# A change to a kernel

A Trainium2 kernel in raw Bass. Each change is traced through the code before it is run; then its result is given, and at the end why.

## The inputs

From the reference program:

~~~python
kernel_name = 'mk_flamingo_gated_d2_seqx_r2_7758e7'
~~~

The reference program's inputs, by name, type and shape:

~~~text
x: float32 [2, 2048, 512]
ctx_1024: float32 [2, 154, 512]
mask_BxS2_ik0: int32 [2, 154]
g_xattn: float32 [2]
g_ffn: float32 [2]
L0_xattn_Wq: float32 [512, 512]
L0_xattn_bq: float32 [512]
L0_xattn_Wk: float32 [512, 512]
L0_xattn_bk: float32 [512]
L0_xattn_Wv: float32 [512, 512]
L0_xattn_bv: float32 [512]
L0_xattn_Wo: float32 [512, 512]
L0_xattn_bo: float32 [512]
L0_ffn_W: float32 [8, 512, 512]
L0_ffn_b: float32 [8, 512]
L0_ffn_logits: float32 [8]
L0_ffn_u: float32 [8]
L1_xattn_Wq: float32 [512, 512]
L1_xattn_bq: float32 [512]
L1_xattn_Wk: float32 [512, 512]
L1_xattn_bk: float32 [512]
L1_xattn_Wv: float32 [512, 512]
L1_xattn_bv: float32 [512]
L1_xattn_Wo: float32 [512, 512]
L1_xattn_bo: float32 [512]
L1_ffn_w1: float32 [2048, 512]
L1_ffn_b1: float32 [2048]
L1_ffn_w2: float32 [512, 2048]
L1_ffn_b2: float32 [512]
~~~

## The kernel

This version passes the check below. Parts that the changes do not touch are left out, as marked.

~~~python
from contextlib import ExitStack
import numpy as np
import concourse.bass as bass
from concourse import mybir
FP32 = mybir.dt.float32
FP32R = mybir.dt.float32r
BF16 = mybir.dt.bfloat16
I32 = mybir.dt.int32
U32 = mybir.dt.uint32
ALU = mybir.AluOpType
ACT = mybir.ActivationFunctionType
AX = mybir.AxisListType
P = 128
B, S, D = 2, 2048, 512
KEYS = 154
HEADS = 16
HD = D // HEADS
F = 2048
OPS = 8
LAYERS = 2
CH = D // P
HPG = P // HD
TOK = 512
SUB = TOK // P
TILES = B * S // P
STEPS_B = S // TOK
STEPS = B * STEPS_B
# ... lines 28 to 30 left out
FC = F // P
# ... lines 32 to 35 left out
Q_EPS = 1e-8
MAGIC = 12582912.0
CREDIT = 1
# ... lines 39 to 42 left out
DRAIN = {16: [("Q", 2)], 17: [("Q", 3)], 19: [("PV", 3)], 20: [("WO", 0)], 21: [("WO", 1)], 22: [("WO", 2)],
         23: [("WO", 3)]}
OF_BEFORE = (("Q", 2), ("Q", 3), ("PV", 3), ("WO", 0), ("WO", 1), ("WO", 2), ("WO", 3))
OF_NEXT = (("XT", 0), ("XT", 1), ("XT", 2), ("XT", 3), ("Q", 0), ("Q", 1))
def select(table, leave_out):
    events, uses, his = {}, 0, 0
    for k in sorted(table):
        events[k] = []
        for kind, i in table[k]:
            if (kind, i) not in leave_out:
                events[k].append((kind, i, uses, his))
                uses, his = uses + 1, his + (kind != "WO")
    return events, uses, his
EVENTS = {"first": select(WINDOW, OF_BEFORE),
          "full": select(WINDOW, ()),
          "last": select(WINDOW, OF_NEXT),
          "drain": select(DRAIN, ()),
          "end": select(DRAIN, (("Q", 2), ("Q", 3)))}
CARRIED = ("PV", 2, -1, -1)
KV_USES, KV_HIS = CH + 2, CH
PROLOGUE = 2 * CH
FULL_USES, FULL_HIS = EVENTS["full"][1:]
DENSE = [("OUT", 0), ("XT", 0), ("XT", 1), ("OUT", 1), ("XT", 2), ("XT", 3), ("OUT", 2), ("OUT", 3)]
# ... lines 66 to 72 stand in the diff
            return ctx.enter_context(nc.sbuf_tensor(name, shape, dt))
        def sem(name):
            return ctx.enter_context(nc.semaphore(name))
        wa_hi = sb("wa_hi", [P, CH, D], FP32R)
        wa_lo = sb("wa_lo", [P, CH, D], FP32R)
        wo_hi = sb("wo_hi", [P, CH, D], FP32R)
        wo_lo = sb("wo_lo", [P, CH, D], FP32R)
        k_hi = sb("k_hi", [P, CH, HPG * KEYS], FP32R)
        k_lo = sb("k_lo", [P, CH, HPG * KEYS], FP32R)
        v_main = sb("v_main", [P, D], FP32)
        v_rem = sb("v_rem", [P, CH, P], FP32)
        xt_hi = sb("xt_hi", [P, CH, TOK], FP32R)
        xt_lo = sb("xt_lo", [P, CH, TOK], FP32R)
        ot_hi = sb("ot_hi", [P, CH, TOK], FP32R)
        ot_lo = sb("ot_lo", [P, CH, TOK], FP32R)
        q_hi = sb("q_hi", [P, CH, TOK], FP32R)
        q_lo = sb("q_lo", [P, CH, TOK], FP32R)
        xn = sb("xn", [P, SUB, D], FP32)
# ... lines 91 to 93 left out
        pT = sb("pT", [P, HPG + 1, TOK], FP32)
# ... lines 95 to 100 left out
        stats = sb("stats", [P, SUB, 6], FP32)
        meanvar = sb("meanvar", [P, SUB, 2], FP32)
        vareps = sb("vareps", [P, SUB], FP32)
        rstd = sb("rstd", [P, SUB], FP32)
# ... lines 105 to 113 left out
        ps = ctx.enter_context(nc.psum_tensor("ps", [P, 8, 512], FP32))
        consts = sem("consts")
        zeroed = sem("zeroed")
        small_in = sem("small_in")
# ... lines 118 to 134 left out
        a_free = sem("a_free")
# ... lines 136 to 162 left out
        def tile_of(n):
            return flat(X[:, bass.ds(n, 1), :])
# ... lines 165 to 189 left out
        def layer_program(eng, l, kv, prologue, units):
            def one(kind, b, step):
# ... lines 192 to 208 left out
        def schedule(kind):
            events = EVENTS[kind][0]
            draining = kind in ("drain", "end")
# ... lines 212 to 219 left out
        def _(sp):
# ... lines 221 to 251 left out
            idx = sp.value_load(gidx[0:1, 0:1], min_val=0, max_val=OPS - 1)
# ... lines 253 to 263 left out
        def _(pool):
# ... lines 265 to 293 left out
            def units(l, b, step, a, h, kind, a_static):
                ks, draining, carried, _ = schedule(kind)
# ... lines 296 to 318 left out
        def _(act):
# ... lines 320 to 345 left out
            def exps(l, unit0, k, carried):
                act.wait_ge(pn_done, unit0 + ((k - 1 if carried else max(k - 1, 0)) + CREDIT))
                for h in range(HPG):
                    if l == 0:
                        if h == 0:
                            act.wait_ge(max_done, unit0 + (k + 1))
                        src = sc[:, k % 2, h, :]
                    else:
                        if h % 2 == 0:
                            act.wait_ge(max_done, unit0 * 2 + (2 * k + h // 2 + 1 - STEPS * UNITS))
                        src = score_bank(2 * k + h // 2)[:, (h % 2) * KEYS:(h % 2 + 1) * KEYS]
# ... lines 357 to 369 left out
            def event(l, kind, i, bank, use):
                if kind == "XT":
                    upper(use, bank, xt_hi[:, i, :])
                elif kind == "Q":
                    upper(use, bank, q_hi[:, i, :], bias_cols[:, 3 * l, i:i + 1])
                elif kind == "PV":
                    upper(use, bank, ot_hi[:, i, :], bias_cols[:, 3 * l + 2, i:i + 1])
            def kv(l, b):
                a0, _ = at["kv", l, b]
                for g in range(CH):
                    act.wait_ge(a_full, a0 + g + 1)
                    act.activation(k_tmp[:, g, :], work(a0 + g)[:, 0:KEYS], ACT.Identity, scale=SCALE,
                                   bias=bk_scaled[:, l, g:g + 1]).then_inc(k_tmp_done, 1)
# ... lines 383 to 394 left out
            def units(l, b, step, a, h, kind, a_static):
                unit0 = (step + l * STEPS) * UNITS
                ks, draining, carried, events_of = schedule(kind)
# ... lines 398 to 422 left out
        def _(dve):
# ... lines 424 to 450 left out
            def lower_of_weights(n, done, pairs):
                dve.wait_ge(raw_in, n)
                for j, (dst, src, hi) in enumerate(pairs):
                    dve.wait_ge(split_hi, done + j + 1)
                    dve.tensor_tensor(dst, src, hi.bitcast(FP32), ALU.subtract).then_inc(split_lo, 1)
            def statistics(n, which):
                for s in which:
                    dve.bn_stats(stats[:, s, :], tile_of(n + s)).then_inc(stats_done, 1)
            def aggregates(ln):
                dve.wait_ge(stats_done, (ln + 1) * SUB)
                dve.memset(vareps[:, :], LN_EPS)
                for s in range(SUB):
                    dve.bn_aggr(meanvar[:, s, :], stats[:, s, :]).then_inc(aggr_done, 1)
            def normalised(ln, n, which):
                for s in which:
                    if s == 0:
                        dve.wait_ge(rstd_done, ln + 1)
                    dve.tensor_scalar(xn[:, s, :], tile_of(n + s), meanvar[:, s, 0:1], rstd[:, s:s + 1],
                                      ALU.subtract, ALU.mult).then_inc(xn_ready, 1)
# ... lines 470 to 473 left out
            def lower(hi_count, bank, dst, hi, bias=None):
                dve.wait_ge(hi_done, hi_count)
                if bias is None:
                    dve.tensor_tensor(dst, bank, hi.bitcast(FP32), ALU.subtract).then_inc(a_free, 1)
                else:
                    dve.scalar_tensor_tensor(out=dst, in0=bank, scalar=bias, in1=hi.bitcast(FP32),
                                             op0=ALU.add, op1=ALU.subtract).then_inc(a_free, 1)
            def residual(use, bank, n, gate_col, pre):
                dve.wait_ge(a_full, use + 1)
                dve.wait_ge(pre_added, pre)
                dve.scalar_tensor_tensor(out=tile_of(n), in0=bank, scalar=gate[:, gate_col:gate_col + 1],
                                         in1=tile_of(n), op0=ALU.mult, op1=ALU.add).then_inc(a_free, 1)
            def maxima(l, b, unit0, k):
                for half in range(2):
                    v = 2 * k + half
                    dve.wait_ge(s_full, unit0 * 2 + (v + 1))
                    bank = score_bank(v).rearrange("p (h k) -> p h k", h=2)
# ... lines 491 to 496 left out
                if l == 0:
                    dve.wait_ge(s_free, unit0 * 2 + (2 * k + 2 + CREDIT))
# ... lines 499 to 505 left out
                    dve.tensor_scalar(nmax[:, k % 2, :], smax[:, k % 2, :], -1.0, None, ALU.mult).then_inc(max_done, 1)
            def reciprocals(l, unit0, k):
                if l == 0:
                    dve.wait_ge(exp_done, unit0 + (k + 1))
                else:
                    dve.wait_ge(s_free, unit0 * 2 + (2 * k + 2 + CREDIT))
                dve.reciprocal(rec[:, k % 2, :], rsum[:, k % 2, :]).then_inc(rec_done, 1)
            def copy_pT(unit0, k):
                g, s = k // SUB, k % SUB
                dve.wait_ge(t_full, unit0 + (k + 1 + CREDIT))
# ... lines 516 to 519 left out
            def event(l, kind, i, bank, use, hi_count, step):
                if kind == "XT":
                    lower(hi_count, work(bank), xt_lo[:, i, :], xt_hi[:, i, :])
                elif kind == "Q":
                    lower(hi_count, work(bank), q_lo[:, i, :], q_hi[:, i, :], bias_cols[:, 3 * l, i:i + 1])
                elif kind == "PV":
                    lower(hi_count, work(bank), ot_lo[:, i, :], ot_hi[:, i, :], bias_cols[:, 3 * l + 2, i:i + 1])
                else:
                    residual(use, work(bank), step * SUB + (i - SUB), 2 * l, step * SUB + ((LN[l] - 1) * SUB + i + 1))
            def kv(l, b):
                a0, h0 = at["kv", l, b]
                for g in range(CH):
# ... lines 532 to 536 left out
                    i.then_inc(a_free, 1)
                dve.wait_ge(a_full, a0 + CH + 1)
                dve.tensor_copy(v_main[:, :], work(a0 + CH)).then_inc(a_free, 1)
# ... lines 540 to 544 left out
                i.then_inc(a_free, 1)
            def prologue(l):
# ... lines 547 to 553 left out
                for i in range(PROLOGUE):
                    event(l, "XT" if i < CH else "Q", i % CH, a0 + i, a0 + i, h0 + i + 1, 0)
            def units(l, b, step, a, h, kind, a_static):
                unit0 = (step + l * STEPS) * UNITS
                ks, draining, carried, events_of = schedule(kind)
                ln, n_next = step + (LN[l] + 1), (step + 1) * SUB
                for k in ks:
                    if not draining:
                        maxima(l, b, unit0, k)
# ... lines 563 to 569 stand in the diff
                        if k < 2:
                            statistics(n_next, (2 * k, 2 * k + 1))
                        if k == 1:
                            aggregates(ln)
                        if k in (2, 3):
                            normalised(ln, n_next, (2 * k - 4, 2 * k - 3))
                if (l, kind, b) == (0, "first", 0):
                    dve.wait_ge(x_in1, 16)
            layer_program(dve, 0, kv, prologue, units)
            dve.wait_ge(a_free, at["dense start"][0])
# ... lines 580 to 587 left out
            def dense_step(step, a, h, j, turned, norm):
                hi = 0
                for n, (kind, i) in enumerate(DENSE if turned else [e for e in DENSE if e[0] == "OUT"]):
# ... lines 591 to 615 left out
        def _(pe):
            pe.sem_inc(t_full, CREDIT)
            pe.wait_ge(consts, 4)
            def three_passes(out, pairs):
                n = 3 * len(pairs)
                j = 0
                for (w_hi, w_lo), (m_hi, m_lo) in pairs:
                    for w, m in ((w_hi, m_hi), (w_hi, m_lo), (w_lo, m_hi)):
                        last = nc.tensor.matmul(out, w, m, start=(j == 0), stop=(j == n - 1))
                        j += 1
                return last
            def transposes(bank, c, ln):
                for s in range(SUB):
                    if c == 0 and s == 0:
                        pe.wait_ge(xn_ready, (ln + 1) * SUB)
                    last = nc.tensor.transpose(work(bank)[:, s * P:(s + 1) * P], xn[:, s, c * P:(c + 1) * P], ident[:, :])
                last.then_inc(a_full, 1)
# ... lines 633 to 640 left out
            def values(bank, g):
                nc.tensor.matmul(work(bank), v_rem[:, g, :], pT[:, HPG, :], start=True, stop=False, skip_group_check=True)
                for h in range(HPG):
                    last = nc.tensor.matmul(work(bank)[h * HD:(h + 1) * HD, :],
                                            v_main[:, (g * HPG + h) * HD:(g * HPG + h + 1) * HD], pT[:, h, :],
                                            start=False, stop=(h == HPG - 1), skip_group_check=True)
                last.then_inc(a_full, 1)
            def kv(l, b):
                a0, _ = at["kv", l, b]
                pe.wait_ge(raw_in, (48, 128, 192, 272)[l * B + b])
                for g in range(CH):
                    if a0 + g >= 2:
                        pe.wait_ge(a_free, a0 + g - 1)
                    for c in range(CH):
                        last = nc.tensor.matmul(work(a0 + g)[:, 0:KEYS], raw_a[:, c, g * P:(g + 1) * P],
                                                ctx_t[:, c, :], start=(c == 0), stop=(c == CH - 1))
                    last.then_inc(a_full, 1)
                pe.wait_ge(a_free, a0 + CH - 1)
                for c in range(CH):
                    last = nc.tensor.matmul(work(a0 + CH), ctx_t[:, c, 0:P], raw_b[:, c, :],
                                            start=(c == 0), stop=(c == CH - 1))
                last.then_inc(a_full, 1)
                pe.wait_ge(a_free, a0 + CH)
                for h in range(HPG):
                    for c in range(CH):
                        last = nc.tensor.matmul(
# ... lines 667 to 669 left out
                last.then_inc(a_full, 1)
            def prologue(l):
                a0, _ = at["prologue", l]
                for c in range(CH):
                    pe.wait_ge(a_free, a0 + c - 1)
                    transposes(c, c, LN[l])
                pe.wait_ge(a_free, a0 + CH)
                pe.wait_ge(split_lo, 3 * l + 1)
                for m in range(CH):
                    pe.wait_ge(a_free, a0 + CH + max(m - 1, 0))
                    queries(m, m)
            def units(l, b, step, a, h, kind, a_static):
                unit0 = (step + l * STEPS) * UNITS
                group0 = (step + l * STEPS) * CH
                ks, draining, carried, events_of = schedule(kind)
                if (kind, b) == ("first", 0):
                    pe.wait_ge(split_lo, 3 * l + 2)
                for k in ks:
                    if not draining:
                        g, s = k // SUB, k % SUB
                        q = slice(s * P, (s + 1) * P)
                        if k == 0:
                            pe.wait_ge(a_free, a - 2 if carried else a)
                        for half in range(2):
                            v = 2 * k + half
                            pe.wait_ge(s_free, unit0 * 2 + ((v - 3 if carried else max(v - 3, 0)) + CREDIT))
# ... lines 696 to 698 left out
                    for name, i, use, _ in events_of(k):
                        pe.wait_ge(a_free, a + (use if (name, i) == ("WO", 0) else use - 1))
                        bank = a_static + use
# ... lines 702 to 707 left out
                        else:
                            back = 1 if i == CH - 1 and not draining else 0
                            pe.wait_ge(ptm_out, unit0 + ((i + 1) * SUB - back * UNITS + CREDIT))
                            pe.wait_ge(ptr_out, group0 + (i + 1 - back * CH + CREDIT))
                            values(bank, i)
                    t = k - LAG_T
                    if (carried or t >= 0) and t < UNITS:
                        pe.wait_ge(pn_done, unit0 + (t + 1 + CREDIT))
                        pe.wait_ge(ptm_out, unit0 + (t + CREDIT))
                        s = t % SUB
                        if s == 0:
                            pe.wait_ge(ptr_out, group0 + (t // SUB + CREDIT))
                        nc.tensor.transpose(PTR[:, s * P:(s + 1) * P], pn_rem[:, t % 2, :], ident[:, :])
                        for h in range(HPG):
                            i = nc.tensor.transpose(PTM[:, h * P:(h + 1) * P], pn_main[:, t % 2, h, :], ident[:, :])
# ... lines 723 to 725 left out
            for c in range(CH):
                pe.wait_ge(a_free, a0 + c - 1)
# ... lines 728 to 730 left out
            def dense_step(step, a, j, turned):
                for n, (kind, i) in enumerate(DENSE if turned else [e for e in DENSE if e[0] == "OUT"]):
                    pe.wait_ge(a_free, a + (0 if n == 0 else n - 1))
# ... lines 734 to 736 left out
                        out_rows(n, i, hi_bufs[j], lo_bufs[j], wa_hi, wa_lo)
            a0, _ = at["dense"]
            with pe.Fori(0, (STEPS - 2) // 2) as it:
                for j in range(2):
                    dense_step(it * 2 + j, it * (2 * DENSE_USES) + (a0 + j * DENSE_USES), j, True)
            kv(1, 0)
            a0, _ = at["dense end"]
# ... lines 744 to 752 stand in the diff
            return ctx.enter_context(nc.sbuf_tensor(name, shape, dt))
        def sem(name):
            return ctx.enter_context(nc.semaphore(name))
        xq_t = sb("xq_t", [P, CH, B * S], BF16)
        w1_t = sb("w1_t", [P, CH, F], BF16)
        w2_t = sb("w2_t", [P, FC, D], BF16)
        raw = sb("raw", [P, FC, D], FP32)
        h_relu = sb("h_relu", [P, HB, TOK], FP32)
        rounded = sb("rounded", [P, 2, D], BF16)
        diag = sb("diag", [P, P], FP32)
# ... lines 763 to 776 stand in the diff
        col = sb("col", [P, 12, FC], FP32)
        one = sb("one", [P, 16], FP32)
        b1_c = sb("b1_c", [P, FC], FP32)
        b2_r = sb("b2_r", [P, D], FP32)
        s2_r = sb("s2_r", [P, D], FP32)
        row_tmp = sb("row_tmp", [P, 3, D], FP32)
        gate_raw = sb("gate_raw2", [P, 4], FP32)
        gate = sb("gate2", [P, 4], FP32)
        ps = ctx.enter_context(nc.psum_tensor("ps2", [P, 8, 512], FP32))
        consts = sem("q_consts")
        w1_in = sem("q_w1_in")
        w2_in = sem("q_w2_in")
# ... lines 789 to 798 stand in the diff
        aggr_done = sem("q_aggr")
        rstd_done = sem("q_rstd")
# ... lines 801 to 810 stand in the diff
        rows_done = sem("q_rows")
        h_full = sem("q_hf")
        h_relued = sem("q_hr")
        h_rounded = sem("q_hi")
        o_full = sem("q_of")
        o_scaled = sem("q_os")
        o_done = sem("q_od")
        pre_added = sem("q_pre")
# ... lines 819 to 837 stand in the diff
                sp.dma_start(ov[:, bass.ds(it * SUB, SUB), :], X[:, bass.ds(it * SUB, SUB), :]).then_inc(stored, 16)
            sp.wait_ge(stored, 16 * STEPS)
        @block.gpsimd
        def _(pool):
            pool.memset(ones[:, :], 1.0).then_inc(consts, 1)
            pool.memset(magic[:, :], MAGIC).then_inc(consts, 1)
            pool.memset(neg_half[:, :], -0.5).then_inc(consts, 1)
            pool.tensor_copy(ident_b[:, :], ident[:, :]).then_inc(consts, 1)
            pool.wait_ge(consts, 3)
            pool.wait_ge(aggr_done, 1)
            pool.tensor_scalar(vareps[:, :], meanvar[:, :, 1], LN_EPS, None, ALU.add).then_inc(rstd_done, 1)
            pool.wait_ge(rstd_done, 1)
            pool.tensor_tensor(rstd[:, :], vareps[:, :], neg_half[:, :], ALU.pow).then_inc(rstd_done, 1)
            pool.wait_ge(rows_done, 2)
            with pool.Fori(0, TILES) as n:
                pool.tensor_tensor(tile_of(n), tile_of(n), b2_r[:, :], ALU.add).then_inc(pre_added, 1)
# ... lines 854 to 890 stand in the diff
                    act.wait_ge(h_full, it * FC + (f + 1))
                    act.wait_ge(h_rounded, it * FC + (max(f + 1 - HB, 0) + CREDIT))
                    act.activation(h_relu[:, f % HB, :], ps[:, f % HB, :], ACT.Relu, scale=col[:, 8, f:f + 1],
                                   bias=col[:, 9, f:f + 1]).then_inc(h_relued, 1)
        @block.vector
        def _(dve):
            steps = [0]
            def step(i):
                steps[0] += 1
                i.then_inc(vec, 1)
                dve.wait_ge(vec, steps[0])
            def magic_round(dst, v, tmp, keep):
                step(dve.tensor_scalar(tmp, v, MAGIC, -MAGIC, ALU.add, ALU.add))
                step(dve.tensor_tensor(keep, v, v, ALU.mult))
                step(dve.tensor_scalar(keep, keep, 2.0**44, None, ALU.is_lt))
# ... lines 906 to 977 stand in the diff
            step(dve.tensor_scalar(col[:, 5, :], col[:, 5, :], 0.0, None, ALU.max))
            step(dve.tensor_reduce(one[:, 2:3], col[:, 5, :], axis=AX.X, op=ALU.max))
            maximum_of_partitions(1)
            step(dve.tensor_scalar(one[:, 6:7], one[:, 3:4], Q_EPS, 1.0 / 255.0, ALU.max, ALU.mult))
            step(dve.reciprocal(one[:, 7:8], one[:, 6:7]))
            step(dve.tensor_scalar(col[:, 8, :], sc1, one[:, 7:8], None, ALU.mult))
            dve.tensor_scalar(col[:, 9, :], bq1, one[:, 7:8], None, ALU.mult).then_inc(h_scaled, 1)
            dve.wait_ge(gate_done, 1)
            v2, t2, k2 = (row_tmp[:, j, :] for j in range(3))
            step(dve.tensor_scalar(s2_r[:, :], s2_r[:, :], one[:, 6:7], None, ALU.mult))
            step(dve.reciprocal(v2, s2_r[:, :]))
            step(dve.tensor_tensor(v2, v2, b2_r[:, :], ALU.mult))
            magic_round(v2, v2, t2, k2)
            step(dve.tensor_tensor(v2, v2, s2_r[:, :], ALU.mult))
            dve.tensor_scalar(b2_r[:, :], v2, gate[:, 3:4], None, ALU.mult).then_inc(rows_done, 1)
            dve.tensor_scalar(s2_r[:, :], s2_r[:, :], gate[:, 3:4], None, ALU.mult).then_inc(rows_done, 1)
            dve.wait_ge(rows_done, 2)
            with dve.Fori(0, STEPS) as it:
                for f in range(FC):
                    dve.wait_ge(h_relued, it * FC + (f + 1 + CREDIT))
                    if f == 0:
                        dve.wait_ge(o_full, it * SUB + CREDIT)
                    dve.tensor_scalar(h_q[:, f, :], h_relu[:, f % HB, :], MAGIC, -MAGIC, ALU.add, ALU.add).then_inc(h_rounded, 1)
                for s in range(SUB):
                    dve.wait_ge(o_full, it * SUB + (s + 1 + CREDIT))
                    dve.wait_ge(pre_added, it * SUB + (s + 1))
                    if s >= 2:
                        dve.wait_ge(o_done, it * SUB + (s - 1))
                    dve.tensor_tensor(row_tmp[:, s % 2, :], ps[:, 4 + s % 2, :], s2_r[:, :], ALU.mult).then_inc(o_scaled, 1)
                    dve.wait_ge(o_scaled, it * SUB + (s + 1 + CREDIT))
                    n = it * SUB + s
                    dve.tensor_tensor(tile_of(n), tile_of(n), row_tmp[:, s % 2, :], ALU.add).then_inc(o_done, 1)
        @block.tensor
# ... lines 1011 to 1055 stand in the diff
                    pe.wait_ge(h_relued, it * FC + (max(f + 1 - HB, 0) + CREDIT))
                    h_chunk(f % HB, it, f).then_inc(h_full, 1)
                for s in range(SUB):
                    pe.wait_ge(o_scaled, it * SUB + (max(s - 1, 0) + CREDIT))
                    for f in range(FC):
                        if s == 0:
                            pe.wait_ge(h_rounded, it * FC + (f + 1 + CREDIT))
                        last = nc.tensor.matmul(ps[:, 4 + s % 2, :], h_q[:, f, s * P:(s + 1) * P], w2_t[:, f, :],
                                                start=(f == 0), stop=(f == FC - 1))
                    last.then_inc(o_full, 1)
def flamingo(nc, x, ctxT, mask, gates, cols, rows, weights, W0, logits, u, w1, b1_cols, w2, b2_row, out):
    ctx = ExitStack()
    with ctx:
        def sb(name, shape, dt):
            return ctx.enter_context(nc.sbuf_tensor(name, shape, dt))
        def sem(name):
# ... lines 1072 to 1079 stand in the diff
    nc = bacc.Bacc("TRN2", target_bir_lowering=False, num_devices=1)
    arrays = {}
    def give(name, a):
        a = np.ascontiguousarray(a)
        arrays[name] = a
        return nc.dram_tensor(name, a.shape, mybir.dt.from_np(a.dtype), kind="ExternalInput").ap()
    i = {k: np.asarray(v) for k, v in inputs.items()}
    def columns(name, a):
        return give(name, a.reshape(-1, P).T)
    x = give("x_in", i["x"].reshape(B * S, D))
    ctxT = give("ctx_T", i["ctx_1024"].reshape(B * KEYS, D).T)
    mask = give("mask_in", i["mask_BxS2_ik0"].reshape(B * KEYS))
    gates = give("gates", np.stack([i["g_xattn"], i["g_ffn"]], axis=1).reshape(4))
    cols, rows, weights = [], [], []
    for l in range(LAYERS):
        pre = f"L{l}_xattn_"
        cols.append([columns(f"b{n}{l}", i[pre + "b" + n]) for n in "qkv"])
        rows.append(give(f"bo{l}", i[pre + "bo"]))
        weights.append([give(f"W{n}T{l}", i[pre + "W" + n].T) for n in "qkvo"])
    rows.append(give("b0_in", i["L0_ffn_b"]))
    W0 = give("W0", i["L0_ffn_W"])
    logits = give("logits", i["L0_ffn_logits"].reshape(1, OPS))
    u = give("u", i["L0_ffn_u"].reshape(1, OPS))
    w1, w2 = give("w1", i["L1_ffn_w1"]), give("w2", i["L1_ffn_w2"])
    b1_cols, b2_row = columns("b1_in", i["L1_ffn_b1"]), give("b2_in", i["L1_ffn_b2"])
# ... lines 1105 to 1108 left out
~~~

## The check

Each version is built for the chip and then run in the instruction-level simulator with its race detector on. The run must end, and the outputs must be finite and agree with the reference within bounds. A version can fail by a data race, a semaphore race, a deadlock, NaN or inf, wrong values, a read of memory that it has not written, or a refusal by the build. The simulator fills memory that was never written with NaN and refuses most reads of bytes that still belong to an earlier tile.

## Change 1, to the kernel above

~~~diff
--- before.py
+++ after.py
@@ -66,7 +66,7 @@
 DENSE_USES = len(DENSE)
 def flat(ap):
     return ap.rearrange("p a n -> p (a n)")
-def attention_layers(nc, x, ctxT, mask, gates, cols, rows, weights, W0, logits, u, X, ident):
+def attention_layers(nc, x, ctxT, mask, gates, cols, rows, weights, W0, logits, u, X, ident, x_stats, row_max):
     ctx = ExitStack()
     with ctx:
         def sb(name, shape, dt):
@@ -563,7 +563,13 @@
                     if (carried or k >= 1) and k - 1 < UNITS:
                         reciprocals(l, unit0, k - 1)
                     for name, i, use, hi in events_of(k - 1):
-                        event(l, name, i, a_static + use, a + use, h + (hi + 1), step + 1 if draining else step)
+                        of = step + 1 if draining else step
+                        event(l, name, i, a_static + use, a + use, h + (hi + 1), of)
+                        if (l, name) == (1, "WO"):
+                            n = of * SUB + (i - SUB)
+                            dve.wait_ge(a_free, a + (use + 1))
+                            dve.tensor_reduce(row_max[:, bass.ds(n, 1)], tile_of(n), axis=AX.X, op=ALU.max)
+                            dve.bn_stats(flat(x_stats[:, bass.ds(n, 1), :]), tile_of(n))
                     if l == 1 and (carried or k >= LAG_T) and k - LAG_T < UNITS:
                         copy_pT(unit0, k - LAG_T)
                     if kind in ("first", "full"):
@@ -744,9 +750,21 @@
             dense_step(STEPS - 2, a0, 0, True)
             dense_step(STEPS - 1, a0 + DENSE_USES, 1, False)
             layer_program(pe, 1, kv, prologue, units)
-def quantised_ffn(nc, w1, b1_cols, w2, b2_row, gates, out, X, ident):
-    PIECES = 2 * FC
+def quantised_ffn(nc, w1, b1_cols, w2, b2_row, gates, out, X, ident, x_stats, row_max):
     HB = 4
+    PAIRS = FC // 2
+    PAIR_BANKS = (0, 1, 2, 0, 1, 2, 0, 1)
+    PAIR_CREDIT = 3
+    FIRST_JOBS = [("x", i) for i in range(SUB)] + [("w1", i) for i in range(SUB)]
+    rest = [("w1", i) for i in range(SUB, FC)] + [("x", i) for i in range(SUB)]
+    STEP0 = [rest[2 * i:2 * i + 2] for i in range(PAIRS)]
+    LOOP = [[[("x", 0)], [("x", 1)], [("w2", 2 * j)], [], [("x", 2)], [("x", 3)], [("w2", 2 * j + 1)], []]
+            for j in range(2)]
+    LAST = [[], [("w2", 0)], [], [("w2", 1)], [], [("w2", 2)], [("w2", 3)], []]
+    JOBS0 = len(FIRST_JOBS) + len(rest)
+    LOOP_JOBS = sum(len(jobs) for steps in LOOP for jobs in steps)
+    LOOPS = (STEPS - 2) // 2
+    JOBS = JOBS0 + LOOPS * LOOP_JOBS + CH
     ctx = ExitStack()
     with ctx:
         def sb(name, shape, dt):
@@ -763,14 +781,15 @@
         ones = sb("ones", [P, P], FP32)
         ident_b = sb("ident_b", [P, P], BF16)
         magic = sb("magic", [P, 1], FP32)
-        s_w = sb("s_w", [P, 2, FC], FP32)
-        r_w = sb("r_w", [P, 2, FC], FP32)
-        stats = sb("stats2", [P, TILES, 6], FP32)
+        s_w1 = sb("s_w1", [P, FC], FP32)
+        r_w1 = sb("r_w1", [P, FC], FP32)
+        s_w2 = sb("s_w2", [P, 1], FP32)
+        r_w2 = sb("r_w2", [P, 1], FP32)
         meanvar = sb("meanvar2", [P, TILES, 2], FP32)
         vareps = sb("vareps2", [P, TILES], FP32)
         rstd = sb("rstd2", [P, TILES], FP32)
         neg_half = sb("neg_half2", [P, TILES], FP32)
-        row_max = sb("row_max", [P, TILES], FP32)
+        norm_max = sb("norm_max", [P, TILES], FP32)
         x_bias = sb("x_bias", [P, TILES], FP32)
         x_scale = sb("x_scale", [P, TILES], FP32)
         h_max = sb("h_max", [P, STEPS, FC], FP32)
@@ -789,10 +808,10 @@
         small_in = sem("q_small")
         vec = sem("q_vec")
         w_scaled = sem("q_ws")
-        w_magic = sem("q_wm")
-        w_rounded = sem("q_wr")
-        w_turned = sem("q_wt")
-        w_out = sem("q_wo")
+        scaled = sem("q_js")
+        rounded_done = sem("q_jr")
+        turned = sem("q_jt")
+        turned_out = sem("q_jo")
         gate_done = sem("q_gate")
         diag_done = sem("q_diag")
         srow_full = sem("q_srow")
@@ -801,10 +820,8 @@
         part_max = sem("q_pmax")
         global_max = sem("q_gmax")
         x_scaled = sem("q_xs")
-        x_relu = sem("q_xr")
-        x_rounded = sem("q_xi")
-        x_turned = sem("q_xt")
-        x_out = sem("q_xo")
+        w2_vec = sem("q_w2v")
+        s2_done = sem("q_s2")
         m_full = sem("q_mf")
         m_free = sem("q_mr")
         h_scaled = sem("q_hs")
@@ -819,19 +836,48 @@
         stored = sem("q_st")
         block = ctx.enter_context(nc.Block())
         h_q = raw[:, 0:FC // 2, :].rearrange("p f d -> p (f d)").bitcast(BF16).rearrange("p (f n) -> p f n", f=FC)
-        def psum_bf16(bank):
-            return ps[:, bank, 0:TOK // 2].bitcast(BF16)
+        def turned_bank(j):
+            return ps[:, 7, (j % 2) * 256:(j % 2) * 256 + TOK // 2].bitcast(BF16)
+        def pair_banks(i):
+            return 2 * PAIR_BANKS[i]
+        def pairs_before(i):
+            return max(k for k in range(-PAIRS, i) if PAIR_BANKS[k % PAIRS] == PAIR_BANKS[i]) + 1
+        def first_pass(eng, before, start_step, pair, job, middle=lambda: None):
+            def step_of(step, c, j0, j0_static, pairs, new_chunk):
+                start_step(step, c if new_chunk else None)
+                n = 0
+                for i in range(PAIRS):
+                    n_before = n
+                    n += len(pairs[i])
+                    jobs = [(j0 + k, j0_static + k, kind, step + 1, idx, c)
+                            for k, (kind, idx) in enumerate(pairs[i], n_before)]
+                    pair(step, i, lambda: [job(*a) for a in jobs])
+            for k, (kind, idx) in enumerate(FIRST_JOBS):
+                before(k)
+                job(k, k, kind, 0, idx, None)
+            before(len(FIRST_JOBS))
+            step_of(0, None, len(FIRST_JOBS), len(FIRST_JOBS), STEP0, False)
+            middle()
+            per_step = LOOP_JOBS // 2
+            with eng.Fori(0, LOOPS) as it:
+                for j in range(2):
+                    step_of(it * 2 + (j + 1), it, it * LOOP_JOBS + (JOBS0 + j * per_step), JOBS0 + j * per_step,
+                            LOOP[j], j == 0)
+            last = JOBS0 + LOOPS * LOOP_JOBS
+            step_of(STEPS - 1, LOOPS, last, last, LAST, True)
         def tile_of(n):
             return flat(X[:, bass.ds(n, 1), :])
         @block.sync
         def _(sp):
-            sp.dma_start(raw[:, :, :], w1.rearrange("(f p) d -> p f d", p=P)).then_inc(w1_in, 16)
+            w1_v, w2_v = w1.rearrange("(f p) d -> p f d", p=P), w2.rearrange("(c p) (r d) -> c p r d", p=P, d=D)
+            for c in range(CH):
+                sp.dma_start(raw[:, 4 * c:4 * c + 4, :], w1_v[:, 4 * c:4 * c + 4, :]).then_inc(w1_in, 16)
             sp.dma_start(b1_c[:, :], b1_cols).then_inc(small_in, 16)
             sp.dma_start(b2_r[:, :], b2_row.partition_broadcast(P)).then_inc(small_in, 16)
             sp.dma_start(gate_raw[:, :], gates.partition_broadcast(P)).then_inc(small_in, 16)
-            sp.wait_ge(w_magic, FC)
-            sp.dma_start(raw[:, :, :].rearrange("p (c r) d -> p c (r d)", c=CH),
-                         w2.rearrange("(c p) f -> p c f", p=P)).then_inc(w2_in, 16)
+            for c in range(CH):
+                sp.wait_ge(scaled, SUB + 4 * c + 4)
+                sp.dma_start(raw[:, 4 * c:4 * c + 4, :], w2_v[c]).then_inc(w2_in, 16)
             ov = out.rearrange("(t p) n -> p t n", p=P)
             with sp.Fori(0, STEPS) as it:
                 sp.wait_ge(o_done, it * SUB + SUB)
@@ -854,37 +900,48 @@
         @block.scalar
         def _(act):
             act.sem_inc(h_relued, CREDIT)
+            act.wait_ge(consts, 4)
+            def copy_out(j, j_static, kind, step, i, c):
+                act.wait_ge(turned, j + 1)
+                src = turned_bank(j_static).rearrange("p (i q) -> p i q", i=4)
+                if kind == "x":
+                    dst = xq_t[:, :, bass.ds((step * SUB + i) * P, P)]
+                elif kind == "w1":
+                    dst = w1_t[:, :, i * P:(i + 1) * P]
+                else:
+                    dst = w2_t[:, 4 * i:4 * i + 4, bass.ds(c * P, P)]
+                act.activation(dst, src, ACT.Copy).then_inc(turned_out, 1)
+            def scale_job(j, j_static, kind, step, i, c):
+                if j_static >= 2:
+                    act.wait_ge(rounded_done, j - 1)
+                dst = h_relu[:, j_static % 2, :]
+                if kind == "x":
+                    if j_static == 0:
+                        act.wait_ge(x_scaled, 1)
+                    n = step * SUB + i
+                    a = act.activation(dst, tile_of(n), ACT.Relu, scale=x_scale[:, bass.ds(n, 1)],
+                                       bias=x_bias[:, bass.ds(n, 1)])
+                elif kind == "w1":
+                    act.wait_ge(w_scaled, i // 4 + 1)
+                    a = act.activation(dst, raw[:, i, :], ACT.Identity, scale=r_w1[:, i:i + 1], bias=magic[:, :])
+                else:
+                    act.wait_ge(w_scaled, CH + 1 + c)
+                    a = act.activation(dst, flat(raw[:, bass.ds(c * 4 + i, 1), :]), ACT.Identity, scale=r_w2[:, :],
+                                       bias=magic[:, :])
+                a.then_inc(scaled, 1)
+            held = []
+            def job(*a):
+                scale_job(*a)
+                if held:
+                    copy_out(*held.pop())
+                held.append(a)
+            def flush():
+                if held:
+                    copy_out(*held.pop())
+            first_pass(act, lambda k: None, lambda step, c: None,
+                       lambda step, i, jobs: (jobs(), flush() if i == PAIRS - 1 else None), job)
             act.wait_ge(small_in, 48)
             act.activation(gate[:, :], gate_raw[:, :], ACT.Tanh).then_inc(gate_done, 1)
-            act.wait_ge(consts, 4)
-            def copy_piece(p):
-                act.wait_ge(w_turned, p + 1)
-                src = psum_bf16(p % 2).rearrange("p (i q) -> p i q", i=4)
-                if p < FC:
-                    dst = w1_t[:, :, p * P:(p + 1) * P]
-                else:
-                    c, r = (p - FC) // 4, (p - FC) % 4
-                    dst = w2_t[:, 4 * r:4 * r + 4, c * P:(c + 1) * P]
-                act.activation(dst, src, ACT.Copy).then_inc(w_out, 1)
-            for p in range(PIECES):
-                if p % FC == 0:
-                    act.wait_ge(w_scaled, p // FC + 1)
-                c = p if p < FC else (p - FC) // 4
-                if p >= 2:
-                    act.wait_ge(w_rounded, p - 1)
-                act.activation(h_relu[:, p % 2, :], raw[:, p % FC, :], ACT.Identity, scale=r_w[:, p // FC, c:c + 1],
-                               bias=magic[:, :]).then_inc(w_magic, 1)
-                if p >= 2:
-                    copy_piece(p - 2)
-            copy_piece(PIECES - 2)
-            copy_piece(PIECES - 1)
-            act.wait_ge(x_scaled, 1)
-            act.wait_ge(w_rounded, PIECES)
-            for n in range(TILES):
-                if n >= 2:
-                    act.wait_ge(x_rounded, n - 1)
-                act.activation(h_relu[:, n % 2, :], X[:, n, :], ACT.Relu, scale=x_scale[:, n:n + 1],
-                               bias=x_bias[:, n:n + 1]).then_inc(x_relu, 1)
             act.wait_ge(h_scaled, 1)
             with act.Fori(0, STEPS) as it:
                 for f in range(FC):
@@ -906,72 +963,84 @@
                 step(dve.tensor_tensor(tmp, tmp, v, ALU.subtract))
                 step(dve.tensor_tensor(tmp, tmp, keep, ALU.mult))
                 step(dve.tensor_tensor(dst, v, tmp, ALU.add))
-            for buffers_free in (h_rounded, m_free, o_scaled):
+            for buffers_free in (h_rounded, o_scaled, s2_done):
                 dve.sem_inc(buffers_free, CREDIT)
+            dve.sem_inc(m_free, PAIR_CREDIT)
             for n in range(TILES):
-                dve.bn_stats(stats[:, n, :], X[:, n, :])
-            step(dve.tensor_reduce(row_max[:, :], X[:, :, :], axis=AX.X, op=ALU.max))
-            for n in range(TILES):
-                i = dve.bn_aggr(meanvar[:, n, :], stats[:, n, :])
+                i = dve.bn_aggr(meanvar[:, n, :], x_stats[:, n, :])
             i.then_inc(aggr_done, 1)
-            for j, arrived in enumerate((w1_in, w2_in)):
-                n = FC if j == 0 else CH
-                dve.wait_ge(arrived, 16)
-                src = raw[:, :, :] if j == 0 else raw[:, :, :].rearrange("p (c r) d -> p c (r d)", c=CH)
-                step(dve.tensor_reduce(s_w[:, j, 0:n], src, axis=AX.X, op=ALU.max, apply_absolute_value=True))
-                step(dve.tensor_scalar(s_w[:, j, 0:n], s_w[:, j, 0:n], Q_EPS, 1.0 / 127.0, ALU.max, ALU.mult))
-                dve.reciprocal(r_w[:, j, 0:n], s_w[:, j, 0:n]).then_inc(w_scaled, 1)
-                for p in range(j * FC, (j + 1) * FC):
-                    dve.wait_ge(w_magic, p + 1)
-                    if p >= 2:
-                        dve.wait_ge(w_turned, p - 1)
-                    dve.tensor_scalar(rounded[:, p % 2, :], h_relu[:, p % 2, :], -MAGIC, None, ALU.add).then_inc(w_rounded, 1)
+            def scales_of_w1(c):
+                dve.wait_ge(w1_in, 16 * (c + 1))
+                s, r = s_w1[:, 4 * c:4 * c + 4], r_w1[:, 4 * c:4 * c + 4]
+                step(dve.tensor_reduce(s, raw[:, 4 * c:4 * c + 4, :], axis=AX.X, op=ALU.max, apply_absolute_value=True))
+                step(dve.tensor_scalar(s, s, Q_EPS, 1.0 / 127.0, ALU.max, ALU.mult))
+                dve.reciprocal(r, s).then_inc(w_scaled, 1)
+            def scales_of_w2(c):
+                dve.wait_ge(w2_in, c * 16 + 16)
+                dve.tensor_reduce(s_w2[:, :], raw[:, bass.ds(c * 4, 4), :], axis=AX.XY, op=ALU.max,
+                                  apply_absolute_value=True).then_inc(w2_vec, 1)
+                dve.wait_ge(w2_vec, c * 2 + 1)
+                dve.tensor_scalar(s_w2[:, :], s_w2[:, :], Q_EPS, 1.0 / 127.0, ALU.max, ALU.mult).then_inc(w2_vec, 1)
+                dve.wait_ge(w2_vec, c * 2 + 2)
+                dve.reciprocal(r_w2[:, :], s_w2[:, :]).then_inc(w_scaled, 1)
+                dve.tensor_scalar(diag[:, :], ident[:, :], s_w2[:, :], None, ALU.mult).then_inc(diag_done, 1)
             def maximum_of_partitions(j):
                 dve.tensor_scalar(diag[:, :], ident[:, :], one[:, 2 * j:2 * j + 1], None, ALU.mult).then_inc(part_max, 1)
                 dve.wait_ge(global_max, j + 1)
-                step(dve.tensor_reduce(one[:, 2 * j + 1:2 * j + 2], ps[:, 6, 0:P], axis=AX.X, op=ALU.max))
+                step(dve.tensor_reduce(one[:, 2 * j + 1:2 * j + 2], ps[:, 6, P:2 * P], axis=AX.X, op=ALU.max))
             dve.wait_ge(rstd_done, 2)
-            step(dve.tensor_tensor(row_max[:, :], row_max[:, :], meanvar[:, :, 0], ALU.subtract))
-            step(dve.tensor_tensor(row_max[:, :], row_max[:, :], rstd[:, :], ALU.mult))
-            step(dve.tensor_reduce(one[:, 0:1], row_max[:, :], axis=AX.X, op=ALU.max))
+            step(dve.tensor_tensor(norm_max[:, :], row_max[:, :], meanvar[:, :, 0], ALU.subtract))
+            step(dve.tensor_tensor(norm_max[:, :], norm_max[:, :], rstd[:, :], ALU.mult))
+            step(dve.tensor_reduce(one[:, 0:1], norm_max[:, :], axis=AX.X, op=ALU.max))
             maximum_of_partitions(0)
             step(dve.tensor_scalar(one[:, 4:5], one[:, 1:2], Q_EPS, 1.0 / 255.0, ALU.max, ALU.mult))
             step(dve.reciprocal(one[:, 5:6], one[:, 4:5]))
             step(dve.tensor_scalar(x_scale[:, :], rstd[:, :], one[:, 5:6], None, ALU.mult))
             step(dve.tensor_scalar(x_bias[:, :], meanvar[:, :, 0], -1.0, None, ALU.mult))
             dve.tensor_tensor(x_bias[:, :], x_bias[:, :], x_scale[:, :], ALU.mult).then_inc(x_scaled, 1)
-            for c in range(CH):
-                if c:
-                    dve.wait_ge(srow_full, c)
-                dve.tensor_scalar(diag[:, :], ident[:, :], s_w[:, 1, c:c + 1], None, ALU.mult).then_inc(diag_done, 1)
-            dve.wait_ge(srow_full, CH)
-            dve.tensor_copy(s2_r[:, :], ps[:, 7, :]).then_inc(vec, 1)
-            steps[0] += 1
-            def copy_x(n):
-                dve.wait_ge(x_turned, n + 1)
-                dve.tensor_copy(xq_t[:, :, n * P:(n + 1) * P],
-                                psum_bf16(2 + n % 2).rearrange("p (i q) -> p i q", i=4)).then_inc(x_out, 1)
-            for n in range(TILES):
-                dve.wait_ge(x_relu, n + 1)
-                if n >= 2:
-                    dve.wait_ge(x_turned, n - 1)
-                dve.tensor_scalar(rounded[:, n % 2, :], h_relu[:, n % 2, :], MAGIC, -MAGIC, ALU.add, ALU.add).then_inc(x_rounded, 1)
-                if n >= 1:
-                    copy_x(n - 1)
-            copy_x(TILES - 1)
+            def job(j, j_static, kind, step_of_x, i, c):
+                dve.wait_ge(scaled, j + 1)
+                if j_static >= 2:
+                    dve.wait_ge(turned, j - 1)
+                if kind == "x":
+                    a = dve.tensor_scalar(rounded[:, j_static % 2, :], h_relu[:, j_static % 2, :], MAGIC, -MAGIC,
+                                          ALU.add, ALU.add)
+                else:
+                    a = dve.tensor_scalar(rounded[:, j_static % 2, :], h_relu[:, j_static % 2, :], -MAGIC, None, ALU.add)
+                a.then_inc(rounded_done, 1)
+            scales_before = {SUB: 0, 2 * SUB: 1}
+            scales_at_pair = {1: 2, 3: 3}
+            chunk = [None]
+            def before(k):
+                if k in scales_before:
+                    scales_of_w1(scales_before[k])
+            def start_step(step_now, c):
+                chunk[0] = c
+                if c is not None:
+                    scales_of_w2(c)
+            def pair(step_now, i, jobs):
+                if isinstance(step_now, int) and step_now == 0 and i in scales_at_pair:
+                    scales_of_w1(scales_at_pair[i])
+                jobs()
+                dve.wait_ge(m_full, step_now * PAIRS + (i + 1))
+                b = pair_banks(i)
+                dve.tensor_reduce(flat(h_max[:, bass.ds(step_now, 1), 2 * i:2 * i + 2]), ps[:, b:b + 2, :], axis=AX.X,
+                                  op=ALU.max).then_inc(m_free, 1)
+                if chunk[0] is not None and i == 3:
+                    c = chunk[0]
+                    dve.wait_ge(srow_full, c + 1)
+                    dve.tensor_copy(s2_r[:, bass.ds(c * P, P)], ps[:, 6, 0:P]).then_inc(s2_done, 1)
             sc1, bq1, v1, t1, k1 = (col[:, j, :] for j in range(5))
-            dve.wait_ge(small_in, 48)
-            step(dve.tensor_scalar(sc1, s_w[:, 0, :], one[:, 4:5], None, ALU.mult))
-            step(dve.reciprocal(v1, sc1))
-            step(dve.tensor_tensor(v1, v1, b1_c[:, :], ALU.mult))
-            magic_round(bq1, v1, t1, k1)
-            step(dve.tensor_tensor(bq1, bq1, sc1, ALU.mult))
-            with dve.Fori(0, STEPS) as it:
-                for f in range(0, FC, 2):
-                    dve.wait_ge(m_full, it * (FC // 2) + (f // 2 + 1))
-                    dve.tensor_reduce(flat(h_max[:, bass.ds(it, 1), f:f + 2]), ps[:, f % 8:f % 8 + 2, :], axis=AX.X,
-                                      op=ALU.max).then_inc(m_free, 1)
-            dve.wait_ge(m_free, STEPS * FC // 2 + CREDIT)
+            def scale_and_bias_of_h():
+                dve.wait_ge(small_in, 48)
+                step(dve.tensor_scalar(sc1, s_w1[:, :], one[:, 4:5], None, ALU.mult))
+                step(dve.reciprocal(v1, sc1))
+                step(dve.tensor_tensor(v1, v1, b1_c[:, :], ALU.mult))
+                magic_round(bq1, v1, t1, k1)
+                step(dve.tensor_tensor(bq1, bq1, sc1, ALU.mult))
+            first_pass(dve, before, start_step, pair, job, scale_and_bias_of_h)
+            dve.wait_ge(s2_done, CH + CREDIT)
+            dve.wait_ge(m_free, STEPS * PAIRS + PAIR_CREDIT)
             step(dve.tensor_reduce(col[:, 5, :], h_max[:, :, :].rearrange("p s f -> p f s"), axis=AX.X, op=ALU.max))
             step(dve.tensor_tensor(col[:, 5, :], col[:, 5, :], sc1, ALU.mult))
             step(dve.tensor_tensor(col[:, 5, :], col[:, 5, :], bq1, ALU.add))
@@ -1011,45 +1080,45 @@
         def _(pe):
             pe.sem_inc(o_full, CREDIT)
             pe.wait_ge(consts, 4)
-            for p in range(PIECES):
-                pe.wait_ge(w_rounded, p + 1)
-                if p >= 2:
-                    pe.wait_ge(w_out, p - 1)
-                for i in range(4):
-                    last = nc.tensor.transpose(psum_bf16(p % 2)[:, i * P:(i + 1) * P], rounded[:, p % 2, i * P:(i + 1) * P],
-                                               ident_b[:, :])
-                last.then_inc(w_turned, 1)
             def spread_maxima(j):
                 pe.wait_ge(part_max, j + 1)
-                nc.tensor.matmul(ps[:, 6, 0:P], ones[:, :], diag[:, :], start=True, stop=True).then_inc(global_max, 1)
+                nc.tensor.matmul(ps[:, 6, P:2 * P], ones[:, :], diag[:, :], start=True, stop=True).then_inc(global_max, 1)
             spread_maxima(0)
-            for c in range(CH):
-                pe.wait_ge(diag_done, c + 1)
-                nc.tensor.matmul(ps[:, 7, c * P:(c + 1) * P], ones[:, :], diag[:, :], start=True, stop=True)\
-                    .then_inc(srow_full, 1)
-            for n in range(TILES):
-                pe.wait_ge(x_rounded, n + 1)
-                if n >= 2:
-                    pe.wait_ge(x_out, n - 1)
-                for i in range(4):
-                    last = nc.tensor.transpose(psum_bf16(2 + n % 2)[:, i * P:(i + 1) * P],
-                                               rounded[:, n % 2, i * P:(i + 1) * P], ident_b[:, :])
-                last.then_inc(x_turned, 1)
+            def job(j, j_static, kind, step, i, c):
+                pe.wait_ge(rounded_done, j + 1)
+                if j_static >= 2:
+                    pe.wait_ge(turned_out, j - 1)
+                for q in range(4):
+                    last = nc.tensor.transpose(turned_bank(j_static)[:, q * P:(q + 1) * P],
+                                               rounded[:, j_static % 2, q * P:(q + 1) * P], ident_b[:, :])
+                last.then_inc(turned, 1)
             def h_chunk(bank, it, f):
                 for c in range(CH):
                     last = nc.tensor.matmul(ps[:, bank, :], w1_t[:, c, f * P:(f + 1) * P],
                                             xq_t[:, c, bass.ds(it * TOK, TOK)], start=(c == 0), stop=(c == CH - 1))
                 return last
-            pe.wait_ge(x_out, TILES)
-            pe.wait_ge(w_out, PIECES)
-            with pe.Fori(0, STEPS) as it:
-                for f in range(FC):
-                    if f % 2 == 0:
-                        pe.wait_ge(m_free, it * (FC // 2) + (max(f // 2 - 3, 0) + CREDIT))
-                    last = h_chunk(f % 8, it, f)
-                    if f % 2:
-                        last.then_inc(m_full, 1)
-            pe.wait_ge(m_free, STEPS * FC // 2 + CREDIT)
+            chunk = [None]
+            def start_step(step, c):
+                chunk[0] = c
+            def pair(step, i, jobs):
+                first = isinstance(step, int) and step == 0
+                if first:
+                    pe.wait_ge(turned_out, SUB + 2 * i + 2)
+                elif i == 0:
+                    pe.wait_ge(turned_out, (step - 1) * (LOOP_JOBS // 2) + JOBS0)
+                pe.wait_ge(m_free, step * PAIRS + (pairs_before(i) + PAIR_CREDIT))
+                b = pair_banks(i)
+                h_chunk(b, step, 2 * i)
+                h_chunk(b + 1, step, 2 * i + 1).then_inc(m_full, 1)
+                jobs()
+                if chunk[0] is not None and i == 1:
+                    c = chunk[0]
+                    pe.wait_ge(diag_done, c + 1)
+                    pe.wait_ge(s2_done, c + CREDIT)
+                    nc.tensor.matmul(ps[:, 6, 0:P], ones[:, :], diag[:, :], start=True, stop=True).then_inc(srow_full, 1)
+            first_pass(pe, lambda k: None, start_step, pair, job)
+            pe.wait_ge(turned_out, JOBS)
+            pe.wait_ge(m_free, STEPS * PAIRS + PAIR_CREDIT)
             spread_maxima(1)
             with pe.Fori(0, STEPS) as it:
                 for f in range(FC):
@@ -1072,8 +1141,10 @@
             return ctx.enter_context(nc.semaphore(name))
         X = sb("X", [P, TILES, D], FP32)
         ident = sb("ident", [P, P], FP32)
-        attention_layers(nc, x, ctxT, mask, gates, cols, rows, weights, W0, logits, u, X, ident)
-        quantised_ffn(nc, w1, b1_cols, w2, b2_row, gates, out, X, ident)
+        x_stats = sb("x_stats", [P, TILES, 6], FP32)
+        row_max = sb("row_max", [P, TILES], FP32)
+        attention_layers(nc, x, ctxT, mask, gates, cols, rows, weights, W0, logits, u, X, ident, x_stats, row_max)
+        quantised_ffn(nc, w1, b1_cols, w2, b2_row, gates, out, X, ident, x_stats, row_max)
 def kernel(**inputs):
     import concourse.bacc as bacc
     from concourse.bass_utils import run_bass_kernel_spmd
~~~

### Trace

1. Hunks in order.
 - `attention_layers` takes `x_stats` and `row_max`.
 - After each layer-1 `WO` event, DVE waits on `a_free`, then writes `row_max` and `x_stats`.
 - `quantised_ffn` gets job tables: `PAIR_BANKS`, `PAIR_CREDIT = 3`, `STEP0`, `LOOP`, `LAST`.
 - `s_w`/`r_w` split into `s_w1`, `r_w1`, `s_w2`, `r_w2`; `norm_max` replaces the local `row_max`.
 - Semaphores become `scaled`, `rounded_done`, `turned`, `turned_out`, `w2_vec`, `s2_done`.
 - `turned_bank(j)` puts both transpose buffers in halves of PSUM bank 7.
 - SP splits the w1 and w2 loads into four DMAs each, on `w1_in` and `w2_in`.
 - ACT, DVE and PE interleave jobs with the first pass; bank 6 holds the maxima and the scale row.
 - `flamingo` allocates `x_stats` and `row_max`.

2. Are the new attention reads ordered? `residual` ends in `.then_inc(a_free, 1)`; the new line waits `a_free, a + (use + 1)`. The count is a plus uses before, so use 0 gives a+1. This closes the DVE read-after-write hazard, which the Trainium skill's VectorE page says an in-order queue does not close. Both reads use `tile_of(n)` with the residual's own index. `[P,1]` and `[P,6]` outputs fit. `x_stats` costs 768 bytes and `row_max` 128; the growth is small and part of the attention allocation is not printed, so no total is formed. The `bn_aggr` reads come in the next Block, after the same boundary that X itself crosses.

3. Job counts. FIRST_JOBS is 8, `rest` is 12 + 4 = 16, so JOBS0 = 24. Each LOOP step has 6 jobs, LOOP_JOBS = 12, LOOPS = 3, LAST has 4. JOBS = 24 + 36 + 4 = 64 = 32 x + 16 w1 + 16 w2. Job parity holds, since 6 and 12 are even. Chunk c runs 0, 1, 2 in the loop and 3 at the end.

4. Can the pipeline deadlock? ACT scales job j, then copies job j-1. PE pair 0 waits `turned_out` 6; ACT has copied jobs 0 to 6 once job 7 is scaled. Pair 1 waits 8; copy 7 follows scale 8, which needs `w_scaled` 2 from `before(8)` and `rounded_done` 7. Pair 2 waits 10; copy 9 follows scale 10, needing `rounded_done` 9. DVE reaches jobs 10 and 11 in its pair 1. Pair 7 waits 20, and copy 19 follows scale 20. Step 1 waits 24, met by `flush()` at pair 7. Step 7 waits 6*6+24 = 60, met likewise. No cycle appears.

5. First-pass banks. `pairs_before(0)` finds k = -2 and gives -1: wait 8s + 2, which is pair 8s-2 retired plus 3 credits. i=1 gives 8s+3, i=2 gives 8s+1, i=3 gives 8s+4. Each matches the previous user of its banks, so banks 0 to 5 are sound. Bank 6: `global_max`, `srow_full` and `s2_done` alternate PE and DVE.

6. Buffer reuse. SP waits `scaled` at 8 + 4c, which covers w1 tiles up to 4c+3, before overwriting `raw[4c:4c+4]`. `diag` is rewritten for chunk c only after `srow_full` c at pair 3 of the earlier step. `r_w2` is rewritten after DVE saw `scaled` for the previous chunk's last job. `rounded` waits `turned` j-1, and `h_relu` waits `rounded_done` j-1. These close.

7. Bank 7: does anything keep PE out while ACT reads? Bytes per half are 256 fp32 words: j even takes words 0 to 255, j odd 256 to 511, all in the one 2 KiB bank, on all partitions. PE for job j waits only `turned_out, j - 1`, meaning copies up to j-2 are done. Take j = 1: `if j_static >= 2` skips even that. ACT does scale 0, scale 1, then `copy_out` 0 after `turned` 1. DVE rounds job 1 once `scaled` is 2, which scale 1 gives before copy 0. PE then needs only `rounded_done` 2 to transpose job 1 into the other half, while ACT may be reading half 0. No semaphore lies between copy 0 and transpose 1.

8. A middle trip, j = 10: PE waits `rounded_done` 11 and `turned_out` 9, so copies 0 to 8 are done. Copy 9 reads the odd half as job 10 writes the even half. DVE rounding 10 needs scale 10, which precedes copy 9 on ACT, so nothing holds PE back until copy 9. In LAST, jobs 62 and 63 show the same. The removed code gave each buffer a whole bank (`psum_bf16(p % 2)`). The Trainium skill's PSUM page says two engines on one bank and quadrant collide even at disjoint columns, so the halves give no protection. This is an unordered PSUM bank conflict, recurring almost every job.

9. DMA counting. The four w1 DMAs are issued with no wait between them, all on `w1_in`, and DVE waits 16, 32, 48, 64. The Trainium skill's DMA page says that two DMAs in flight on one semaphore let a later one's engine completions fill the earlier count. So `w1_in >= 16` may pass with part of chunk 0 missing. `w2_in` has the same shape, as SP gates on `scaled` and not on an earlier load. This is a second fault, a wait that different increments can meet. It is reached on DVE at `before(4)`, after the rounding of x jobs 0 to 3, so the bank 7 overlap of jobs 0 and 1 is nearer the start.

10. Remaining numerics: w2 chunk rows, `w2_t[:, 4 * i:4 * i + 4, ...]` and the scale row at `c * P` agree with the old mapping. `norm_max` repeats the old arithmetic. No wrong value follows from indexing.

11. Weighing: two ordering faults stand. The ACT read against the PE write in bank 7 starts with job 1 and has no ordering on any schedule; the shared DMA semaphores come next. The forecast is a data race through the PSUM bank, with a semaphore race as runner-up; a pass would need both half-bank sharing and same-queue DMA counts to be accepted.

Verdict before the run: it fails with a data race (chance of passing: 32 in 100).

### Result

The version failed with a data race.

~~~text
PsumBankConflict: PSUM bank conflict (core 0): PE WRITE(ps2) and the earlier Activation READ(ps2) both use PSUM bank 7, partitions 0-31, and nothing orders them: the earlier instruction is Activation instruction #1503 and engine PE is only synchronized with Activation instructions through #1502.
Prior Instruction I-12382 : ACT Activation wait:S[q_jt]>=1 out=[dt.bfloat16@xq_t_set:[[16384, 128], [4096, 4], [1, 128]]] in=[dt.bfloat16@ps2_set+7168:[[8192, 128], [1, 512]], 0, 1, 0] func=ActivationFunctionType.Copy  update:S[q_jo]++1
Current Instruction I-13603 :  PE Matmult wait:S[q_jr]>=2 out=[dt.bfloat16@ps2_set+7680:[[8192, 128], [1, 128]]] in=[dt.bfloat16@ident_b_set:[[128, 128], [1, 128]], dt.bfloat16@rounded_set+512:[[1024, 128], [1, 128]]] start_tensor_calc=True stop_tensor_calc=True is_transpose=True tile_size=(128, 128) tile_position=(0, 0) 
~~~

## Trying a fix

Step 7 found this fault: PE #13603 writes at byte 7680, bank 7's odd half, with only S[q_jr]>=2, while I-12382 reads from 7168. Each transpose must wait for the previous copy. Step 9's unordered `w1_in` and `w2_in` increments also need waits on SP.

~~~diff
--- before.py
+++ after.py
@@ -872,4 +872,6 @@
             w1_v, w2_v = w1.rearrange("(f p) d -> p f d", p=P), w2.rearrange("(c p) (r d) -> c p r d", p=P, d=D)
             for c in range(CH):
+                if c:
+                    sp.wait_ge(w1_in, 16 * c)
                 sp.dma_start(raw[:, 4 * c:4 * c + 4, :], w1_v[:, 4 * c:4 * c + 4, :]).then_inc(w1_in, 16)
             sp.dma_start(b1_c[:, :], b1_cols).then_inc(small_in, 16)
@@ -878,4 +880,6 @@
             for c in range(CH):
                 sp.wait_ge(scaled, SUB + 4 * c + 4)
+                if c:
+                    sp.wait_ge(w2_in, 16 * c)
                 sp.dma_start(raw[:, 4 * c:4 * c + 4, :], w2_v[c]).then_inc(w2_in, 16)
             ov = out.rearrange("(t p) n -> p t n", p=P)
@@ -1087,6 +1091,6 @@
             def job(j, j_static, kind, step, i, c):
                 pe.wait_ge(rounded_done, j + 1)
-                if j_static >= 2:
-                    pe.wait_ge(turned_out, j - 1)
+                if j_static >= 1:
+                    pe.wait_ge(turned_out, j)
                 for q in range(4):
                     last = nc.tensor.transpose(turned_bank(j_static)[:, q * P:(q + 1) * P],
~~~

Waiting for `turned_out` j puts copy j-1 before transpose j. No cycle follows: `rounded_done` j+1 already implies scale j, after which ACT makes copy j-1, needing only transpose j-1. Each weight load now starts after the earlier counts arrived, so uncounted increments are ordered. No storage is added. The remaining risk is a later fault hidden by the early stop, in the dynamic loop or the layer-1 statistics; a pass is likelier than not. Chance of passing: 82 in 100.

The patched version passed the check.

The pass confirms that ordering copy j-1 before transpose j cures the bank 7 fault; the patched version was not run on a chip. The waits on `w1_in` and `w2_in` were not tested alone. The try's "byte 7680" is false: the message's offsets count bf16 elements, so the write starts at byte 15360 and the read at byte 14336. The patch gives up overlapping a transpose with the previous copy, and weight loads with each other; one semaphore per w1 chunk would keep the w1 overlap.

## Why change 1 failed

The deciding rule is per bank and quadrant, not per address: the PSUM page that step 8 names measures TensorE writes against ScalarE reads colliding even at disjoint columns, with error 1004 and mostly wrong data for the reader. A chip would be harmed when the two overlap in time. Before the change, one bank per buffer, `psum_bf16(p % 2)` and `psum_bf16(2 + n % 2)`, kept them apart.

The trace in hindsight. Step 7 decided it, and step 8 extends it correctly to later jobs.

Step 9's second fault, several loads in flight on `w1_in` and on `w2_in`, was not named by the failing run. Its argument holds: an increment from a later load was ordered neither after DVE's wait nor after the increments which that wait counted. The patched version supplies that order, but no run shows what the check says of these loads without it.

Step 2's order across the two blocks rests partly on left-out lines. The pass bears it out, since the patched version leaves those attention lines unchanged.

To carry over. When a change packs two ping-pong PSUM buffers into column halves of one bank, on the same partitions, check that the write to one half waits for the other half's reader, not only for the reader two jobs back; on trn2 two engines collide by bank and quadrant, whatever the columns.
